# A change to a kernel

A Trainium2 kernel in raw Bass. Each change is traced through the code before it is run; then its result is given, and at the end why.

## The inputs

From the reference program:

~~~python
kernel_name = 'mk_seq_postln_d2_jaxref_r4_e9c903'
~~~

The reference program's inputs, by name, type and shape:

~~~text
L0_attn_x: float32 [8, 512, 256]
L0_attn_Wqkv: float32 [256, 768]
L0_attn_Wproj: float32 [256, 256]
L0_attn_bproj: float32 [256]
L0_attn_alpha: float32 [16]
L0_attn_beta: float32 [16]
L0_attn_gamma: float32 [16]
L0_attn_A: float32 [4, 32, 32]
L0_attn_Wphi1: float32 [4, 32, 16]
L0_attn_bphi1: float32 [4, 16]
L0_attn_Wphi2: float32 [4, 16, 4]
L0_attn_bphi2: float32 [4, 4]
L0_attn_Wpsi1: float32 [4, 32, 32]
L0_attn_bpsi1: float32 [4, 32]
L0_attn_ln_g: float32 [4, 32]
L0_attn_ln_b: float32 [4, 32]
L0_attn_Wpsi2: float32 [4, 32, 4]
L0_attn_bpsi2: float32 [4, 4]
L0_attn_mixing: float32 [4]
L0_attn_temp_scale: float32 []
L0_ffn_slot_query: float32 [1, 16, 256]
L0_ffn_d_Wq: float32 [256, 256]
L0_ffn_d_Wk: float32 [256, 256]
L0_ffn_d_Wv: float32 [256, 256]
L0_ffn_d_Wo: float32 [256, 256]
L0_ffn_d_bq: float32 [256]
L0_ffn_d_bk: float32 [256]
L0_ffn_d_bv: float32 [256]
L0_ffn_d_bo: float32 [256]
L0_ffn_c_Wq: float32 [256, 256]
L0_ffn_c_Wk: float32 [256, 256]
L0_ffn_c_Wv: float32 [256, 256]
L0_ffn_c_Wo: float32 [256, 256]
L0_ffn_c_bq: float32 [256]
L0_ffn_c_bk: float32 [256]
L0_ffn_c_bv: float32 [256]
L0_ffn_c_bo: float32 [256]
L0_ffn_e_ln_g: float32 [16, 256]
L0_ffn_e_ln_b: float32 [16, 256]
L0_ffn_e_W1: float32 [16, 256, 1024]
L0_ffn_e_b1: float32 [16, 1024]
L0_ffn_e_Wg: float32 [16, 256, 1024]
L0_ffn_e_bg: float32 [16, 1024]
L0_ffn_e_W2: float32 [16, 1024, 256]
L0_ffn_e_b2: float32 [16, 256]
L1_attn_Wq: float32 [256, 256]
L1_attn_Wk: float32 [256, 256]
L1_attn_Wv: float32 [256, 256]
L1_attn_Wo: float32 [256, 256]
L1_attn_gn_weight: float32 [256]
L1_attn_gn_bias: float32 [256]
L1_ffn_wqkv: float32 [2, 256, 1536]
L1_ffn_q_scale: float32 [2, 64]
L1_ffn_k_scale: float32 [2, 64]
L1_ffn_wo: float32 [2, 512, 256]
L1_ffn_ln_g: float32 [2, 256]
L1_ffn_ln_b: float32 [2, 256]
L1_ffn_w1: float32 [2, 256, 1364]
L1_ffn_b1: float32 [2, 1364]
L1_ffn_w2: float32 [2, 682, 256]
L1_ffn_b2: float32 [2, 256]
~~~

## The kernel

This version passes the check below. Parts that the changes do not touch are left out, as marked.

~~~python
import concourse.bass as bass
from concourse import mybir
from contextlib import ExitStack
F32 = mybir.dt.float32
BF16 = mybir.dt.bfloat16
ACT = mybir.ActivationFunctionType
ALU = mybir.AluOpType
AX = mybir.AxisListType
P = 128
SEQS, TOKENS, CH = 8, 512, 256
TILES = TOKENS // P
CHUNKS = CH // P
EPS = 1e-5
def split(ap, *sizes):
    names = "abcd"[:len(sizes)]
    return ap.rearrange(f"p ({' '.join(names)}) -> p {' '.join(names)}", **dict(zip(names, sizes)))
# ... lines 17 to 25 left out
    def wait_ge(self, sem, value):
        if isinstance(sem, str):
            value += self.continues.get(sem, ("", 0))[1] if value else 0
            sem = self.s[sem]
        if value > self.seen.get(id(sem), 0):
            self.seen[id(sem)] = value
            self.e.wait_ge(sem, value)
# ... lines 33 to 40 left out
        self.banks, self.place, self.uses, self.counts = banks, {u: n for n, u in enumerate(uses)}, uses, counts
    def bank(self, use):
        return self.banks[self.place[use] % len(self.banks)]
# ... lines 44 to 61 left out
def tasks1():
# ... lines 63 to 69 left out
    for k in range(SEQS):
# ... lines 71 to 76 left out
        if k:
# ... lines 78 to 85 left out
            if k + 1 < SEQS:
                at[4 * k + 4, 0].append(("apply", b, 0))
                at[4 * k + 4, 1].append(("turn0", b, 0))
                at[4 * k + 4, 3].append(("turn1", b, 0))
# ... lines 90 to 94 left out
MISC = ("qk", "v", "shift", "gate", "slot", "proj", "turn0", "turn1")
class Block1:
    SEMS = ["a_made_v", "a_made_p", "a_setup", "a_max", "a_exp", "a_av", "a_shift", "a_qk", "a_v", "a_proj", "a_put0", "a_put1", "a_gate", "a_e", "a_whole", "a_vr",
            "a_rows", "a_xTa", "a_m", "a_prep", "a_out", "a_scale", "a_x", "a_xTd", "a_cutv", "a_cutp", "a_gated", "a_inv", "a_stat", "a_rstd", "a_norm", "a_bias",
            "a_dve", "a_pool", "a_st0", "a_st1", "a_fetch0", "a_fetch1", "a_fetch2", "a_fetch3", "a_shl0", "a_shl1", "a_shl2", "a_shl3", "a_sho0", "a_sho1",
            "a_den_s", "a_den_l", "a_inv_s", "a_inv_l"]
    def layout1(self):
# ... lines 102 to 145 left out
        self.misc = Ring([7], uses, {
            "qk": ("a_whole", 2, 1, 1), "v": ("a_vr", 4, 1, 1), "shift": ("a_rows", 1, 1, 1), "gate": ("a_gated", 0, 1, 1), "slot": ("slot", 0, 0, 1),
            "proj": ("a_x", 4, 1, 1), "turn0": ("a_xTd", 1, 1, 1), "turn1": ("a_xTa", 1, 1, 1)})
# ... lines 149 to 156 left out
        before = None
# ... lines 158 to 189 left out
    def tensor1_values(self, e, w, u, t):
        s, b, g, k = self.s, u // 4, u % 4, u * TILES + t
        ex, v, bank = self.ex[k % 3], self.values[b % 2], self.psum[:, 5 + u % 2]
        w.wait_ge("a_e", 4 * k + 4)
        w.wait_ge("a_vr", 4 * b + 4)
# ... lines 195 to 199 left out
    def tensor1_task(self, e, w, kind, unit, index):
# ... lines 201 to 203 left out
        bank = self.psum[:, 7]
# ... lines 205 to 211 left out
        if kind == "qk":
# ... lines 213 to 215 left out
            for k in range(CHUNKS):
                i = e.matmul(bank, self.w1qkv[:, k, index, c * P:(c + 1) * P], self.xT[:, b, k, 1:], start=k == 0, stop=k == 1)
            i.then_inc(s["a_qk"], 1)
        elif kind == "v":
            w.wait_ge("x%d" % unit, 32)
            for k in range(CHUNKS):
                i = e.matmul(bank[:, 0:CH], self.xT[:, unit, k, 1 + index * P:1 + (index + 1) * P], self.w1qkv[:, k, 2], start=k == 0, stop=k == 1)
# ... lines 223 to 237 left out
        elif kind == "turn0" or kind == "turn1":
            c = 1 if kind == "turn1" else 0
            w.wait_ge("a_norm", unit + 1)
            for t in range(TILES):
                i = e.transpose(bank[:, t * P:(t + 1) * P], self.x_nat[:, unit, t, c * P:(c + 1) * P], self.ident)
# ... lines 243 to 260 left out
        s, S = self.s, self.S
# ... lines 262 to 288 left out
    def scalar1(self, e, w):
# ... lines 290 to 292 left out
        for u, t in self.steps1():
# ... lines 294 to 301 left out
            if t == 1 and 0 <= u + 1 < UNITS:
# ... lines 303 to 306 left out
                e.activation(self.rows16[n % 2][0:ROWS * UNIT], self.psum[0:ROWS * UNIT, 7], ACT.Copy).then_inc(s["a_rows"], 1)
# ... lines 308 to 314 left out
    def scalar1_task(self, e, w, kind, unit, index):
        s, S, bank = self.s, self.S, self.psum[:, 7]
        if kind == "qk":
# ... lines 318 to 324 left out
            if index == 0:
                w.wait_ge("a_setup", 1)
                e.activation(whole, bank, ACT.Copy, scale=self.alpha[:, unit % 2:unit % 2 + 1]).then_inc(s["a_whole"], 1)
            else:
                e.activation(whole, bank, ACT.Copy).then_inc(s["a_whole"], 1)
        elif kind == "v":
# ... lines 331 to 334 left out
            e.activation(self.values[unit % 2][:, index, :, 0:HD1], split(bank[:, 0:CH], H1, HD1), ACT.Copy).then_inc(s["a_vr"], 1)
        elif kind == "turn1":
            w.wait_ge("a_put1", unit + 1)
            e.activation(self.xT[:, unit, 1, 1:], bank, ACT.Copy).then_inc(s["a_xTa"], 1)
        elif kind == "slot" and index == 1:
            w.wait_ge("s_mm", 2)
            e.activation(self.meet.rearrange("p a b -> p (a b)"), bank, ACT.Copy).then_inc(s["s_met"], 1)
        elif kind == "gate":
            ax, hid, phi, psi, dev, sq, rs, pg, psi2 = self.g_area
            if index == 0:
                w.wait_ge("a_gate", 1)
                e.activation(ax[0:32], bank[0:32, 0:P], ACT.Copy).then_inc(s["a_gated"], 1)
# ... lines 347 to 356 left out
        s, S = self.s, self.S
# ... lines 358 to 384 left out
        before = None
# ... lines 386 to 426 left out
    def vector1_task(self, e, w, kind, unit, index):
        s, own, bank = self.s, self.own1, self.psum[:, 7]
# ... lines 429 to 441 left out
        elif kind == "proj":
            x = self.x_nat[:, unit, index]
            w.wait_ge("a_proj", 4 * unit + index + 1)
            w.wait_ge("a_bias", unit + 1)
            e.tensor_tensor(x, x, bank[:, 0:CH], ALU.add).then_inc(s["a_x"], 1)
        elif kind == "norm":
            self.stats_of(e, w, "a_x", [4 * unit + t + 1 for t in range(TILES)], self.norm1[unit % 2], self.x_nat[:, unit], s["a_stat"])
        elif kind == "apply":
            w.wait_ge("a_rstd", unit + 1)
            self.normalise(e, self.norm1[unit % 2], self.x_nat[:, unit], s["a_norm"])
        elif kind == "turn0":
            w.wait_ge("a_put0", unit + 1)
            e.tensor_copy(self.xT[:, unit, 0, 1:], bank).then_inc(s["a_xTd"], 1)
        elif kind == "gate":
            self.vector1_gate(e, w, index, bank)
        elif kind == "slot" and index == 0:
            head_of = split(self.S("head_of"), CHUNKS, 16)
            w.wait_ge("s_mm", 1)
            for f in range(CHUNKS):
                e.tensor_scalar(self.q_T[:, f], bank[:, f * 16:f * 16 + 16], self.S("d_bq")[:, f:f + 1], 0.25, ALU.add, ALU.mult).then_inc(own.up(), 1)
# ... lines 462 to 468 left out
    def cut1(self, e, w, own, done, half, side):
        s, n = self.s, 2 * half + side
        whole, left, part = self.whole[n % 2][:, 0:TOKENS], self.whole[n % 2][:, TOKENS:], self.parts[n % 2]
        w.wait_ge("a_whole", n + 1)
# ... lines 473 to 481 left out
    def vector1_gate(self, e, w, k, bank):
        s, S, own, gated = self.s, self.S, self.own1, self.s["a_gated"]
        ax, hid, phi, psi, dev, sq, rs, pg, psi2 = self.g_area
        if k == 0:
            for b in range(SEQS):
                w.wait_ge("x%d" % b, 32)
                e.tensor_reduce(self.g_mean[:, :, b], self.xT[:, b, :, 1:], AX.X, ALU.add).then_inc(own.up(), 1)
# ... lines 489 to 494 left out
        if k == 2:
            e.tensor_scalar(phi[0:16], bank[0:16, 0:P], S("a_bphi2")[0:16], None, ALU.add).then_inc(gated, 1)
        elif k == 3:
            e.tensor_copy(hid, bank[:, 0:P]).then_inc(gated, 1)
        elif k == 4:
            e.tensor_scalar(psi, bank[:, 0:P], S("a_bpsi1"), None, ALU.add).then_inc(gated, 1)
        elif k == 5:
            e.scalar_tensor_tensor(dev, bank[:, 0:P], -1.0 / 32, psi, ALU.mult, ALU.add).then_inc(gated, 1)
            w.wait_ge(gated, 7)
            e.tensor_tensor(sq, dev, dev, ALU.mult).then_inc(gated, 1)
        elif k == 6:
            e.tensor_scalar(rs, bank[:, 0:P], 1.0 / 32, EPS, ALU.mult, ALU.add).then_inc(gated, 1)
# ... lines 507 to 511 left out
            e.tensor_scalar(dev, dev, S("a_lng"), S("a_lnb"), ALU.mult, ALU.add).then_inc(gated, 1)
        elif k == 7:
            e.tensor_scalar(psi2[0:16], bank[0:16, 0:P], S("a_bpsi2")[0:16], None, ALU.add).then_inc(gated, 1)
# ... lines 515 to 518 left out
        elif k == 8:
            e.scalar_tensor_tensor(self.factor, split(bank[:, 0:32], 4, SEQS), 1.0, spread(S("a_gamma"), [P, 4, SEQS]), ALU.add, ALU.mult).then_inc(gated, 1)
# ... lines 521 to 537 left out
    def gpsimd1_task(self, e, w, kind, unit, index):
# ... lines 539 to 541 left out
        elif kind == "v" and index == 0:
            w.wait_ge("x%d" % unit, 32)
            w.wait_ge("l_small", 16)
            e.tensor_tensor(self.x_nat[:, unit], self.x_nat[:, unit], repeated(self.S("a_bproj"), TILES), ALU.add).then_inc(s["a_bias"], 1)
# ... lines 546 to 564 left out
    def sync1(self, e, w):
# ... lines 566 to 570 left out
        for u, t in self.steps1():
            if t == 1 and 0 <= u + 1 < UNITS:
                n = u + 1
                w.wait_ge("a_rows", n + 1)
# ... lines 575 to 616 left out
TAIL = [("apply", 6, 0), ("gather", 7, 0), ("turn0", 6, 0), ("turn1", 6, 0), ("s", 0, 0), ("s", 1, 0), ("inverse", 7, 0), ("s", 2, 0), ("scale", 7, 0), ("scale", 7, 1),
        ("proj", 7, 0), ("proj", 7, 1), ("s", 3, 0), ("proj", 7, 2), ("proj", 7, 3), ("norm", 7, 0), ("s", 4, 0), ("apply", 7, 0), ("s", 5, 0), ("turn0", 7, 0), ("turn1", 7, 0),
        ("s", 6, 0), ("s", 7, 0), ("s", 8, 0), ("s", 9, 0)]
class Block2:
    SEMS = ["l_slot", "l_dw", "l_cw", "l_eb", "s_mm", "s_blk", "s_met", "s_con", "s_sc", "s_turn", "s_take", "s_add", "s_neg", "s_norm", "s_gath", "s_exp", "s_aT", "s_bias",
            "h_mm", "h_v", "h_p", "h_hT", "h_zero", "q_mm", "q_x", "x_up", "x_act", "x_turn", "x_hidT", "x_down", "x_back", "x_mul", "x_out",
            "k_mm", "k_kv", "c_kb", "c_vb", "c_vo", "c_cp", "c_sc", "c_sub", "c_exp", "c_rden", "c_mul", "c_turn", "c_aT", "c_av", "c_x"]
    SEMS += ["l_e%d" % n for n in range(RING2)]
    CONTINUES = {"c_stat": ("a_stat", 8), "c_rstd": ("a_rstd", 8), "c_norm": ("a_rows", 32), "c_put0": ("a_put0", 8), "c_put1": ("a_put1", 8),
                 "c_xT0": ("a_whole", 32), "c_xT1": ("a_xTa", 8)}
# ... lines 627 to 657 left out
    def query(self, b):
        return self.xT[:, b - 1, :, 1:] if b else self.first_query
    def tensor2_slot(self, e, w, n):
# ... lines 661 to 665 left out
        for t in range(2):
            if a < SEQS:
                w.wait_ge("a_xTa", a + 1)
# ... lines 669 to 671 left out
                for k in range(CHUNKS):
                    i = e.matmul(ps[:, t], self.meet[:, k, t * P:(t + 1) * P], self.xT[:, a, k, 1:], start=k == 0, stop=k == 1)
# ... lines 674 to 683 left out
        if c >= 0:
# ... lines 685 to 688 left out
            for k in range(CHUNKS):
                for t in range(TILES):
                    i = e.matmul(ps[:, 4 + c % 2, k * 256:(k + 1) * 256], self.x_nat[:, c, t, k * P:(k + 1) * P], self.aT2[c % 2][:, t].rearrange("p t s -> p (t s)"),
                                 start=t == 0, stop=t == TILES - 1)
            i.then_inc(s["s_take"], 1)
    def tensor2_queries(self, e, w, units):
        for unit in units:
            b, f = QUERIES[unit]
            w.wait_ge("l_cw", 64)
            w.wait_ge("q_x", unit)
            for c in range(CHUNKS):
                i = e.matmul(self.psum[:, 7], self.W2["c_Wq"][:, c, f * P:(f + 1) * P], self.xT[:, b, c, 1:], start=c == 0, stop=c == 1)
            i.then_inc(self.s["q_mm"], 1)
    def tensor2(self, e, w):
# ... lines 703 to 783 left out
        for n in range(SEQS + 4):
# ... lines 785 to 794 left out
            if a < SEQS:
                w.wait_ge("c_kb", 1)
                w.wait_ge("q_x", 2 * SEQS)
# ... lines 798 to 817 left out
                            i = e.matmul(ps[:, 6 + pair, t * 256:(t + 1) * 256], self.p2[c % 2][:, 2 * pair + t, f], self.vo[c % 3][:, f], start=f == 0, stop=f == 1)
                    i.then_inc(s["c_av"], 1)
            if 0 <= d < SEQS:
                w.wait_ge("c_norm", d + 1)
                for k in range(CHUNKS):
                    bank = self.bank2(w, "turn%d" % k, d)
# ... lines 824 to 829 stand in the diff
    def bank2(self, w, kind, unit):
        uses = self.uses2
        place = uses.index((kind, unit))
        if place >= 2:
            kind, unit = uses[place - 2]
            w.wait_ge(*{"vo": ("c_cp", unit + 1), "pT0": ("c_aT", 2 * unit + 1), "pT1": ("c_aT", 2 * unit + 2), "turn0": ("c_xT0", unit + 1), "turn1": ("c_xT1", unit + 1)}[kind])
        return self.psum[:, 4 + place % 2]
    @property
    def uses2(self):
        uses = []
        for n in range(SEQS + 4):
            uses += [("pT0", n - 2), ("pT1", n - 2)] * (0 <= n - 2 < SEQS) + [("vo", n)] * (n < SEQS) + [("turn0", n - 4), ("turn1", n - 4)] * (0 <= n - 4)
        return uses
    def scalar2_slot(self, e, w, n):
        s, ps, a, b = self.s, self.psum, n, n - 1
        for t in range(2):
# ... lines 846 to 850 left out
            if 0 <= b < SEQS:
# ... lines 852 to 854 left out
                e.activation(self.aT2[b % 2][:, :, t], split(ps[:, 2 + t], TILES, P), ACT.Copy).then_inc(s["s_aT"], 1)
    def scalar2_queries(self, e, w, units):
        for unit in units:
            b, f = QUERIES[unit]
            w.wait_ge("q_mm", unit + 1)
            e.activation(self.query(b)[:, f], self.psum[:, 7], ACT.Identity, bias=self.S("c_bq")[:, f:f + 1]).then_inc(self.s["q_x"], 1)
    def scalar2(self, e, w):
# ... lines 862 to 864 left out
        for q in range(4):
# ... lines 866 to 872 left out
            for n in range(2):
# ... lines 874 to 876 left out
                e.activation(hidT[:, 4 * n:4 * n + 4], split(ps[:, 4 + n], 4, P), ACT.Copy).then_inc(s["x_hidT"], 1)
            self.scalar2_queries(e, w, self.queries_in(q, 2))
            self.scalar2_queries(e, w, self.queries_in(q, 3))
        for n in range(SEQS + 4):
            a, c, d, f = n, n - 2, n - 4, n - 3
            if 0 <= c < SEQS:
                if c >= 2:
                    w.wait_ge("c_av", 2 * (c - 1))
                for pair in range(2):
                    w.wait_ge("c_turn", 2 * c + pair + 1)
                    e.activation(self.p2[c % 2][:, 2 * pair:2 * pair + 2].rearrange("p a b c -> p (a b c)"), ps[:, self.place2("pT%d" % pair, c)], ACT.Copy).then_inc(s["c_aT"], 1)
            if a < SEQS:
# ... lines 889 to 891 left out
                e.activation(self.vo[a % 3].rearrange("p a b -> p (a b)"), ps[:, self.place2("vo", a)], ACT.Copy).then_inc(s["c_cp"], 1)
            if 0 <= f < SEQS:
                w.wait_ge("c_rstd", f + 1)
                small, x = self.norm2[f % 2], self.x_nat[:, f]
# ... lines 896 to 899 left out
                w.wait_ge("c_sub", a + 1)
                for half in range(2):
                    x = self.s2[a % 3][:, 512 * half:512 * half + 512]
                    i = e.activation(x, x, ACT.Exp)
                i.then_inc(s["c_exp"], 1)
            if 0 <= d < SEQS:
# ... lines 906 to 911 stand in the diff
        s, ps, a, c = self.s, self.psum, n, n - 2
        if n == 0:
            w.wait_ge("a_st0", 48 * 16)
            w.wait_ge("a_st1", 48 * 16)
        if a < SEQS:
            work = split(self.work2[a % 2][:, 0:1024], 2, TOKENS)
            st = self.work2[a % 2][:, 1024:]
            for t in range(2):
# ... lines 920 to 922 left out
                e.tensor_scalar(work[:, t], ps[:, t], self.const[:, t:t + 1], None, ALU.add).then_inc(s["s_add"], 1)
# ... lines 924 to 938 left out
    def vector2(self, e, w):
        s, S, ps, own = self.s, self.S, self.psum, self.own1
        o, h, tmp, st = self.o2, self.h2, self.tmp2, self.st2
        w.wait_ge("h_mm", 1)
        e.tensor_tensor(tmp, ps[:, 6, 0:256], S("d_bv"), ALU.add).then_inc(s["h_v"], 1)
# ... lines 944 to 947 left out
        e.tensor_tensor(o, ps[:, 0, 0:256], S("d_bo"), ALU.add).then_inc(own.up(), 1)
        w.wait_ge(own.sem, own.n)
        e.tensor_tensor(o, o, S("slot"), ALU.add).then_inc(s["h_v"], 1)
# ... lines 951 to 961 left out
        e.tensor_tensor(h, h, S("e_lnb"), ALU.add).then_inc(s["h_v"], 1)
# ... lines 963 to 968 left out
        for q in range(4):
# ... lines 970 to 976 left out
            for c in range(CHUNKS):
                out = split(self.oT[:, c], SEQS, SLOTS2)[:, :, 4 * q:4 * q + 4]
                i = e.tensor_tensor(out, out, split(split(ps[:, 6, 256:512], CHUNKS, P)[:, c], 4, 32)[:, :, 0:SEQS].rearrange("p j b -> p b j"), ALU.add)
            i.then_inc(s["x_out"], 1)
        w.wait_ge("x_out", 4)
        for c in range(CHUNKS):
            out = split(self.oT[:, c], SEQS, SLOTS2)
            i = e.tensor_tensor(out, out, repeated(split(S("e_b2T"), CHUNKS, SLOTS2)[:, c], SEQS), ALU.add)
        i.then_inc(s["x_out"], 1)
        for n, (bias, scale) in enumerate((("c_bk", 0.25), ("c_bv", 1.0))):
            w.wait_ge("k_mm", n + 1)
            for f in range(CHUNKS):
                i = e.tensor_scalar(self.kvT[:, n, f], ps[:, n, f * P:(f + 1) * P], S(bias)[:, f:f + 1], scale, ALU.add, ALU.mult)
# ... lines 990 to 995 left out
        for n in range(SEQS + 2):
            a, b, c = n, n - 1, n - 2
            if 0 <= b < SEQS:
                x, den, rden = self.s2[b % 3][:, 0:1024], self.s2[b % 3][:, 1088:1152], self.s2[b % 3][:, 1152:1216]
                w.wait_ge("c_exp", b + 1)
                e.tensor_reduce(den, split(x, 64, SLOTS2), AX.X, ALU.add).then_inc(own.up(), 1)
# ... lines 1002 to 1012 left out
            if 0 <= c < SEQS:
                for pair in range(2):
                    y = self.x_nat[:, c, 2 * pair:2 * pair + 2]
                    w.wait_ge("c_av", 2 * c + pair + 1)
                    w.wait_ge("s_bias", c + 1)
                    e.tensor_tensor(y, y, split(ps[:, 6 + pair], 2, 256), ALU.add).then_inc(s["c_x"], 1)
# ... lines 1019 to 1024 stand in the diff
            w.wait_ge("s_take", c + 1)
            e.tensor_tensor(self.x_nat[:, c], self.x_nat[:, c], repeated(self.S("c_bo"), TILES), ALU.add).then_inc(self.s["s_bias"], 1)
    def gpsimd2(self, e, w):
        s, st, own = self.s, self.st2, self.ownp1
        e.memset(self.padded, 0.0).then_inc(s["h_zero"], 1)
        w.wait_ge("h_p", 1)
        e.tensor_scalar(st[:, 9:10], st[:, 7:8], EPS, None, ALU.add).then_inc(s["h_p"], 1)
# ... lines 1032 to 1056 left out
    def sync2(self, e, w):
# ... lines 1058 to 1068 left out
        w.wait_ge("a_xTa", SEQS)
# ... lines 1070 to 1083 left out
        e.dma_start(self.ring2[o % RING2], self.dram[m][x]).then_inc(self.s["l_e%d" % (o % RING2)], 16)
H3, HD3 = 8, 32
SLOTS3 = SEQS + 3
class Block3:
    SEMS = ["l_r", "l_decay"]
    CONTINUES = {
        "r_pq": ("a_qk", 32), "r_nat": ("a_v", 32), "r_kt": ("a_exp", 512), "r_st": ("a_shift", 32), "r_own": ("a_av", 128), "r_y": ("a_max", 512), "r_stat": ("a_gate", 9),
# ... lines 1091 to 1097 stand in the diff
        self.wq3, self.wkv3, self.wo3 = split(ring.take(512), CHUNKS, CH), split(ring.take(1024), CHUNKS, 2 * CH), split(ring.take(512), CHUNKS, CH)
        self.decay3 = [split(ring.take(1024), CHUNKS, TOKENS) for _ in range(2)]
        low = Columns(self.arena, self.R, self.R + 8224)
        self.a3 = [split(low.take(4 * TOKENS), 4, TOKENS) for _ in range(2)]
        self.qk3 = [split(r.take(2048), 2, CHUNKS, TOKENS) for r in (ring, low)]
        nat = [r.take(2048) for r in (ring, low)]
        self.kn3, self.vn3 = ([split(n[:, at:at + 1024], TILES, CH) for n in nat] for at in (0, 1024))
# ... lines 1105 to 1108 left out
        self.norm3 = [few.take(64) for _ in range(2)]
        uses = []
        for n in range(SLOTS3):
            a, b, c, d = n < SEQS, 0 <= n - 1 < SEQS, 0 <= n - 2 < SEQS, 0 <= n - 3
            uses += [("q", n, 0), ("q", n, 1)] * a + [("st", n - 1, 0), ("st", n - 1, 1)] * b + [("turn0", n - 3, 0), ("turn1", n - 3, 0)] * d
            uses += [("k", n, 0), ("k", n, 1), ("nat", n, 0), ("nat", n, 1), ("kt", n, 0), ("kt", n, 1)] * a
            uses += [("wo", n - 2, 0), ("wo", n - 2, 1)] * c + [("stat", n - 1, 0), ("stat", n - 1, 1)] * b
        self.ring3 = Ring([0, 1], uses, {
# ... lines 1117 to 1155 stand in the diff
            w.wait_ge(*emptied)
        return self.psum[:, self.ring3.bank((kind, unit, index))]
    def tensor3_project(self, e, w, kind, b, g):
        w.wait_ge("c_xT0", b + 1)
        w.wait_ge("c_xT1", b + 1)
        bank = self.bank3(w, kind, b, g)
        weights = self.wq3 if kind == "q" else self.wkv3
        for c in range(CHUNKS):
            i = e.matmul(bank, weights[:, c, g * P:(g + 1) * P], self.xT[:, b, c, 1:], start=c == 0, stop=c == 1)
        i.then_inc(self.s["r_pq"], 1)
    def tensor3_values(self, e, w, b, pair):
        bank = self.bank3(w, "nat", b, pair)
        for n in range(2):
            for c in range(CHUNKS):
                at = 1 + (2 * pair + n) * P
                i = e.matmul(bank[:, n * CH:(n + 1) * CH], self.xT[:, b, c, at:at + P], self.wkv3[:, c, CH:], start=c == 0, stop=c == 1)
        i.then_inc(self.s["r_nat"], 1)
    def tensor3_keys(self, e, w, b, g):
        w.wait_ge("r_qk", 4 * b + 3 + g)
        bank = self.bank3(w, "kt", b, g)
        for t in range(TILES):
            i = e.transpose(bank[:, t * P:(t + 1) * P], self.qk3[b % 2][:, 1, g, t * P:(t + 1) * P], self.ident)
        i.then_inc(self.s["r_kt"], 1)
    def tensor3_state(self, e, w, b, g):
        kn, vn = self.kn3[b % 2], self.vn3[b % 2]
        w.wait_ge("r_kn", 2 * b + g + 1)
        w.wait_ge("r_vn", 2 * b + 2)
        bank = self.bank3(w, "st", b, g)
        for t in range(3):
            i = e.matmul(bank[:, t * P:(t + 1) * P], kn[:, t, g * P:(g + 1) * P], vn[:, t, g * P:(g + 1) * P], start=True, stop=True)
        i.then_inc(self.s["r_st"], 1)
    def tensor3_own(self, e, w, b, g):
        qk = self.qk3[b % 2]
        w.wait_ge("r_qk", 4 * b + 4)
        if b == 0 and g == 0:
            w.wait_ge("c_sub", SEQS)
            w.wait_ge("c_xT0", SEQS)
            w.wait_ge("c_aT", 2 * SEQS)
        else:
            w.wait_ge("r_a", 8 * b + 4 * g)
        for t in range(TILES):
            cols = slice(t * P, (t + 1) * P)
            for j in range(4):
                r = slice(32 * j, 32 * j + 32)
                i = e.matmul(self.psum[:, 2 + j, cols], qk[r, 1, g, cols], qk[r, 0, g, cols], start=True, stop=True)
        i.then_inc(self.s["r_own"], 1)
    def tensor3_y(self, e, w, b, g):
        qk, vn, a, s3, bank = self.qk3[b % 2], self.vn3[b % 2], self.a3[g], self.state3[g], self.psum[:, 6 + g]
        if b:
            w.wait_ge("r_yn", 2 * (b - 1) + g + 1)
        else:
            w.wait_ge("c_x", 2 * SEQS)
            w.wait_ge("c_xT1", SEQS)
        w.wait_ge("r_cum", 2 * b + g + 1)
        w.wait_ge("r_a", 8 * b + 4 * g + 4)
        for t in range(1, TILES):
            cols = slice(t * P, (t + 1) * P)
            e.matmul(bank[:, cols], s3[:, t - 1], qk[:, 0, g, cols], start=t == 1, stop=False, skip_group_check=True)
        for t in range(TILES):
            cols = slice(t * P, (t + 1) * P)
            for j in range(4):
                i = e.matmul(bank[32 * j:32 * j + 32, cols], vn[:, t, g * P + 32 * j:g * P + 32 * j + 32], a[:, j, cols],
                             start=False, stop=True, skip_group_check=True)
        i.then_inc(self.s["r_y"], 1)
    def tensor3_stat(self, e, w, b, g):
        w.wait_ge("r_sq", 2 * b + g + 1)
        bank = self.bank3(w, "stat", b, g)
        e.matmul(bank[:, 0:2], self.S("same_head32"), self.st3[g][:, 6:8], start=True, stop=True).then_inc(self.s["r_stat"], 1)
    def tensor3_out(self, e, w, b, pair):
        yn = self.yn3[b % 2]
        w.wait_ge("r_yn", 2 * b + 2)
        bank = self.bank3(w, "wo", b, pair)
        for t in range(2):
            n = 2 * pair + t
            for g in range(2):
                i = e.matmul(bank[:, t * CH:(t + 1) * CH], yn[:, g, n * P:(n + 1) * P], self.wo3[:, g], start=g == 0, stop=g == 1)
        i.then_inc(self.s["r_wo"], 1)
    def tensor3_turn(self, e, w, b):
        w.wait_ge("r_norm", b + 1)
        for c in range(CHUNKS):
            bank = self.bank3(w, "turn%d" % c, b, 0)
            for t in range(TILES):
# ... lines 1238 to 1291 stand in the diff
        w.wait_ge("l_decay", 32)
        if b >= 2:
            w.wait_ge("r_y", 2 * (b - 1))
        e.tensor_tensor(self.qk3[b % 2][:, side, g], self.psum[:, self.ring3.bank((kind, b, g))], self.decay3[side][:, g], ALU.mult).then_inc(self.s["r_qk"], 1)
    def vector3_state(self, e, w, b, g):
        w.wait_ge("r_st", 2 * b + g + 1)
        if b:
            w.wait_ge("r_y", 2 * (b - 1) + g + 1)
        e.tensor_tensor(self.state3[g], split(self.psum[:, self.ring3.bank(("st", b, g)), 0:3 * P], 3, P), repeated(self.S("same_head32"), 3), ALU.mult).then_inc(self.s["r_mask"], 1)
    def vector3_own(self, e, w, b, g):
        w.wait_ge("r_own", 2 * b + g + 1)
        if b:
            w.wait_ge("r_y", 2 * (b - 1) + g + 1)
        for j in range(4):
            e.tensor_tensor(split(self.a3[g][:, j], TILES, P), split(self.psum[:, 2 + j], TILES, P), repeated(self.S("causal"), TILES), ALU.mult).then_inc(self.s["r_a"], 1)
    def vector3_sums(self, e, w, b, g):
        own, st = self.own1, self.st3[g]
        w.wait_ge("r_y", 2 * b + g + 1)
        e.bn_stats(st[:, 0:6], self.psum[:, 6 + g]).then_inc(own.up(), 1)
        w.wait_ge(own.sem, own.n)
        e.bn_aggr(st[:, 6:8], st[:, 0:6]).then_inc(own.up(), 1)
        w.wait_ge(own.sem, own.n)
        e.scalar_tensor_tensor(st[:, 7:8], st[:, 6:7], st[:, 6:7], st[:, 7:8], ALU.mult, ALU.add).then_inc(self.s["r_sq"], 1)
    def vector3_mean(self, e, w, b, g):
        own, st = self.own1, self.st3[g]
        w.wait_ge("r_stat", 2 * b + g + 1)
        e.tensor_scalar(st[:, 8:10], self.psum[:, self.ring3.bank(("stat", b, g)), 0:2], 1.0 / HD3, None, ALU.mult).then_inc(self.s["r_mean"], 1)
        w.wait_ge("r_mean", 2 * b + g + 1)
        e.tensor_tensor(st[:, 10:11], st[:, 8:9], st[:, 8:9], ALU.mult).then_inc(own.up(), 1)
        w.wait_ge(own.sem, own.n)
        e.tensor_tensor(st[:, 11:12], st[:, 9:10], st[:, 10:11], ALU.subtract).then_inc(self.s["r_var"], 1)
    def vector3_normed(self, e, w, b, g):
        own, st, S = self.own1, self.st3[g], self.S
        w.wait_ge("r_rs", 2 * b + g + 1)
        e.tensor_tensor(st[:, 14:15], st[:, 12:13], S("r_gw")[:, g:g + 1], ALU.mult).then_inc(own.up(), 1)
        w.wait_ge(own.sem, own.n)
        e.tensor_tensor(st[:, 15:16], st[:, 8:9], st[:, 14:15], ALU.mult).then_inc(own.up(), 1)
        w.wait_ge(own.sem, own.n)
        e.tensor_tensor(st[:, 16:17], S("r_gb")[:, g:g + 1], st[:, 15:16], ALU.subtract).then_inc(own.up(), 1)
        w.wait_ge(own.sem, own.n)
        if b >= 2:
            w.wait_ge("r_wo", 2 * (b - 1))
        e.tensor_scalar(self.yn3[b % 2][:, g], self.psum[:, 6 + g], st[:, 14:15], st[:, 16:17], ALU.mult, ALU.add).then_inc(self.s["r_yn"], 1)
    def gpsimd3(self, e, w):
        for n in range(1, SLOTS3 - 1):
# ... lines 1337 to 1340 left out
            if c >= 0:
                w.wait_ge("r_sn", c + 1)
                self.rsqrt(e, w, self.norm3[c % 2], self.s["r_rstd"])
# ... lines 1344 to 1346 left out
    def gpsimd3_state(self, e, w, b, g):
        own, s3 = self.ownp1, self.state3[g]
        w.wait_ge("r_mask", 2 * b + g + 1)
        e.tensor_tensor(s3[:, 1], s3[:, 1], s3[:, 0], ALU.add).then_inc(own.up(), 1)
        w.wait_ge(own.sem, own.n)
        e.tensor_tensor(s3[:, 2], s3[:, 2], s3[:, 1], ALU.add).then_inc(self.s["r_cum"], 1)
    def gpsimd3_rsqrt(self, e, w, b, g):
        own, st = self.ownp1, self.st3[g]
        w.wait_ge("r_var", 2 * b + g + 1)
        e.tensor_scalar(st[:, 13:14], st[:, 11:12], EPS, None, ALU.add).then_inc(own.up(), 1)
# ... lines 1357 to 1384 left out
class Block4:
    SEMS = ["m_shifted", "l_wqk4", "l_wv4", "l_wo4", "l_w1", "l_w2", "l_rot", "t_qa", "t_rn", "m_hTa", "m_gelu", "m_half", "m_hp", "m_gate", "m_lin", "m_w2"]
    CONTINUES = {
        "t_qk": ("x_up", 16), "t_v": ("x_turn", 8), "t_turn": ("s_turn", 16), "t_sc": ("s_sc", 16), "t_pT": ("c_turn", 16), "t_av": ("c_av", 16), "t_wo": ("q_mm", 16),
        "m_back0": ("s_take", 8), "m_back1": ("c_sc", 8),
        "t_qp": ("c_exp", 8), "t_sq": ("s_exp", 16), "t_vn": ("a_vr", 48), "t_pTa": ("c_aT", 16), "t_o": ("c_cp", 8), "t_exp": ("x_act", 16), "m_yTa": ("x_hidT", 8),
# ... lines 1391 to 1449 left out
    def tensor4_project(self, e, w, i, side):
# ... lines 1451 to 1455 left out
        else:
            w.wait_ge("r_xTb", SEQS)
            w.wait_ge("r_xTa", SEQS)
        if i:
            w.wait_ge("t_rot", 2 * (i - 1) + side + 1)
        for c in range(CHUNKS):
            at = 1 - c + t * P
            k = e.matmul(self.psum[:, side], self.xT[:, b, c, at:at + P], self.wqkv4[:, c, side], start=c == 0, stop=c == 1)
        k.then_inc(self.s["t_qk"], 1)
    def tensor4_values(self, e, w, i):
# ... lines 1466 to 1471 left out
        for c in range(CHUNKS):
            at = 1 - c + t * P
            k = e.matmul(self.psum[:, 2], self.xT[:, b, c, at:at + P], self.wqkv4[:, c, 2], start=c == 0, stop=c == 1)
# ... lines 1475 to 1494 left out
        for pair in (2 * group, 2 * group + 1):
# ... lines 1496 to 1501 left out
        bank = split(self.psum[:, 3 + pair % 2], 2, 2, P)
# ... lines 1503 to 1526 left out
        for pair in range(PAIRS):
# ... lines 1528 to 1543 left out
        for pair in range(PAIRS):
# ... lines 1545 to 1558 left out
    def tensor4_mlp(self, e, w, slot, part):
        s = self.s
        for m, kind, index in mlp_pieces(slot, part):
# ... lines 1562 to 1578 left out
            if kind == "back":
                w.wait_ge("m_xw", 2 * m + 2)
                for t in range(TILES):
                    i = e.transpose(bank[:, t * P:(t + 1) * P], self.x_nat[:, b, t, index * P:(index + 1) * P], self.ident)
# ... lines 1583 to 1601 left out
    def scalar4(self, e, w):
        for n in range(SLOTS4):
# ... lines 1604 to 1622 left out
            if c is not None:
# ... lines 1624 to 1626 left out
                e.activation(self.o4[0], self.psum[:, 5], ACT.Copy).then_inc(self.s["t_o"], 1)
            self.scalar4_mlp(e, w, n, 4)
    def scalar4_divide(self, e, w, i):
        at, pr, rden = 0 if i % TILES else P, split(self.probs[i % 2][:, 0:2048], H4, 2 * P), self.probs[i % 2][:, 2064:2072]
        w.wait_ge("t_rden", i + 1)
        for pair in (1, 3):
            for h in (2 * pair, 2 * pair + 1):
                k = e.activation(pr[:, h, at:], pr[:, h, at:], ACT.Copy, scale=rden[:, h:h + 1])
            k.then_inc(self.s["t_pna"], 1)
    def scalar4_queries(self, e, w, i):
# ... lines 1637 to 1639 left out
        e.activation(self.qT[i % 2], split(self.psum[:, 3], PAIRS, P), ACT.Copy).then_inc(self.s["t_qp"], 1)
# ... lines 1641 to 1646 left out
    def scalar4_values(self, e, w, i):
# ... lines 1648 to 1650 left out
        e.activation(self.vn[i % 4], self.psum[:, 2], ACT.Copy).then_inc(self.s["t_vn"], 1)
# ... lines 1652 to 1659 left out
    def scalar4_weights(self, e, w, i, pair):
# ... lines 1661 to 1665 left out
        e.activation(self.pT[pair][:, :, at:], b4[:, :, at:], ACT.Copy).then_inc(self.s["t_pTa"], 1)
    def scalar4_mlp(self, e, w, slot, part):
        s, S = self.s, self.S
        for m, kind, index in mlp_pieces(slot, part):
# ... lines 1670 to 1673 left out
            if kind == "back" and index:
                w.wait_ge("m_back1", m + 1)
                e.activation(self.xT[:, b, 1, 1:], bank, ACT.Copy).then_inc(s["m_yTa"], 1)
# ... lines 1677 to 1685 left out
    def vector4(self, e, w):
        for n in range(SLOTS4):
# ... lines 1688 to 1707 left out
            if d is not None:
                x = self.x_nat[:, d // TILES % SEQS, d % TILES]
# ... lines 1710 to 1712 left out
                e.tensor_tensor(x, x, self.psum[:, 2, 0:CH], ALU.add).then_inc(self.s["t_x"], 1)
# ... lines 1714 to 1728 left out
        for pair in (0, 2):
# ... lines 1730 to 1732 left out
    def vector4_max(self, e, w, i, half):
# ... lines 1734 to 1739 left out
        for hh in range(2):
            bank = split(self.psum[:, 3 + hh], 2, 2 * P)
            for n in range(2):
                h = 4 * half + 2 * n + hh
                k = e.tensor_tensor_reduce(out=pr[:, h, at:], in0=bank[:, n, at:], in1=self.S("window_mask")[:, at:], scale=1.0, scalar=-3.4e38,
                                           op0=ALU.add, op1=ALU.max, accum_out=mx[:, h:h + 1])
# ... lines 1746 to 1750 left out
    def vector4_lengths(self, e, w, i):
        work = self.work4[i % 2]
        for side in range(2):
            w.wait_ge("t_sq", 2 * i + side + 1)
            k = e.tensor_reduce(work[:, 2048 + 8 * side:2056 + 8 * side], split(work[:, 1024 + 512 * side:1536 + 512 * side], H4, HD4), AX.X, ALU.add)
# ... lines 1756 to 1782 left out
    def vector4_mlp(self, e, w, slot, part):
        s, S, own = self.s, self.S, self.own1
        if part == 1:
            for m in range(MLPS):
                if slot == MLP_STEP * m + MLP_FIRST + 1:
                    w.wait_ge("m_rstd", m + 1)
                    self.normalise(e, self.norm4[0], split(self.hn, TILES, CH), s["m_norm"])
                if m >= SEQS and slot == MLP_STEP * m + MLP_FIRST + 7:
                    w.wait_ge("f_rstd", m - SEQS + 1)
                    self.normalise(e, self.norm4[1], self.x_nat[:, m - SEQS], s["f_norm"])
        for m, kind, index in mlp_pieces(slot, part):
            l, b = divmod(m, SEQS)
            if kind == "down":
                if index % 2:
                    pair = index // 2
                    x = self.x_nat[:, b, 2 * pair:2 * pair + 2]
                    w.wait_ge("m_w2", 4 * m + index + 1)
                    w.wait_ge("m_bias", m + 1)
                    e.tensor_tensor(x, x, split(self.bank4("down", m, 2 * pair), 2, CH), ALU.add).then_inc(s["m_xw"], 1)
                if index == 3 and l:
                    x = self.x_nat[:, b]
                    w.wait_ge("m_xw", 2 * m + 2)
                    w.wait_ge("x%d" % b, 64)
                    e.tensor_tensor(x, x, split(self.again, TILES, CH), ALU.add).then_inc(s["f_add"], 1)
                    self.stats_of(e, w, "f_add", [b + 1] * TILES, self.norm4[1], x, s["f_stat"])
                continue
            if kind == "shift":
                w.wait_ge("m_half", 2 * m + 2)
                self.stats_of(e, w, "m_shifted", [32 * (m + 1)] * TILES, self.norm4[0], split(self.hn, TILES, CH), s["m_stat"])
                continue
            bank = self.bank4(kind, m, index)
            if kind == "back" and not index:
                w.wait_ge("m_back0", m + 1)
                e.tensor_copy(self.xT[:, b, 0, 1:], bank).then_inc(s["m_yTd"], 1)
            elif kind == "hT" and not index:
                w.wait_ge("m_hp", 2 * m + 1)
                w.wait_ge("l_late", 16)
                e.tensor_scalar(self.hT[:, 0], bank, S(f"l_g{l}")[:, 0:1], S(f"l_b{l}")[:, 0:1], ALU.mult, ALU.add).then_inc(s["m_hTd"], 1)
            elif kind == "lin":
                w.wait_ge("m_lin", 6 * m + index + 1)
                w.wait_ge("m_gelu", 6 * m + index + 1)
                e.scalar_tensor_tensor(self.hidden[index], bank[:, 0:self.hidden[index].shape[1]], split(S(f"b_1{l}"), 2, HID_TILES)[:, 0, index:index + 1], self.hidden[index],
                                       ALU.add, ALU.mult).then_inc(s["m_hid"], 1)
    def gpsimd4(self, e, w):
        s, own = self.s, self.ownp1
        self.gpsimd4_rotary(e, w, 0)
        for n in range(SLOTS4):
            if n == TILES4 // 2 - 3:
                self.gpsimd4_rotary(e, w, 1)
            if n < TILES4:
# ... lines 1833 to 1841 left out
                for side in range(2):
                    x = work[:, 512 * side:512 * side + 512]
                    w.wait_ge("t_rot", 2 * n + side + 1)
                    e.tensor_tensor(x, x, work[:, 1024 + 512 * side:1536 + 512 * side], ALU.add).then_inc(s["t_qa"], 1)
# ... lines 1846 to 1852 left out
    def gpsimd4_mlp(self, e, w, slot):
        s = self.s
        for m in range(MLPS):
            l, b = divmod(m, SEQS)
            r = slot - MLP_STEP * m - MLP_FIRST
            x = self.x_nat[:, b]
# ... lines 1859 to 1866 left out
            elif r == 1:
# ... lines 1868 to 1870 left out
                e.tensor_tensor(x, x, repeated(self.S(f"b_2{l}"), TILES), ALU.add).then_inc(s["m_bias"], 1)
# ... lines 1872 to 1874 left out
    def sync4(self, e, w):
# ... lines 1876 to 1885 left out
        for b in range(SEQS):
            w.wait_ge("r_norm", b + 1)
            e.dma_start(self.kept_dram[b], self.x_nat[:, b].rearrange("p t c -> p (t c)")).then_inc(s["x%d" % b], 16)
# ... lines 1889 to 1916 left out
    def shift4(self, e, w, m):
        x, h, done = self.x_nat[:, m % SEQS, :, P:], split(self.hn, TILES, CH)[:, :, P:], self.s["m_shifted"]
# ... lines 1919 to 1923 left out
    def store4(self, e, w, b):
        w.wait_ge("f_norm", b + 1)
        e.dma_start(self.out[b].rearrange("(t p) c -> p t c", p=P), self.x_nat[:, b]).then_inc(self.s["x%d" % b], 16)
class Program(Block1, Block2, Block3, Block4):
# ... lines 1928 to 1940 left out
            self.psum = ctx.enter_context(nc.psum_tensor("banks", [P, 8, 512], F32))
# ... lines 1942 to 1949 left out
    def layout(self):
        r = Columns(self.arena, 0, self.COLUMNS)
        self.x_nat = split(r.take(SEQS * TILES * CH), SEQS, TILES, CH)
        self.xT = split(r.take(SEQS * CHUNKS * (TOKENS + 1)), SEQS, CHUNKS, TOKENS + 1)
# ... lines 1954 to 1983 left out
    def gpsimd(self, e, w):
        e.memset(self.xT[:, :, :, 0:1], 0.0).then_inc(self.s["edge"], 1)
# ... lines 1986 to 1991 left out
    def sync(self, e, w):
        s, d = self.s, self.dram
        xT = split(d["xT"], SEQS, CHUNKS, TOKENS)
# ... lines 1995 to 1997 left out
        for b in range(SEQS):
            e.dma_start(self.xT[:, b, :, 1:], xT[:, b]).then_inc(s["x%d" % b], 16)
            e.dma_start(self.x_nat[:, b], d["x"][b].rearrange("(t p) c -> p t c", p=P)).then_inc(s["x%d" % b], 16)
# ... lines 2001 to 2010 left out
    def stats_of(self, e, w, name, values, small, x, done):
        stats, mv, own = split(small[:, 0:24], TILES, 6), split(small[:, 24:32], TILES, 2), self.own1
        for t in range(TILES):
            w.wait_ge(name, values[t])
            e.bn_stats(stats[:, t], x[:, t]).then_inc(own.up(), 1)
        w.wait_ge(own.sem, own.n)
        for t in range(TILES):
            i = e.bn_aggr(mv[:, t], stats[:, t])
        i.then_inc(done, 1)
    def rsqrt(self, e, w, small, done):
        own, mv = self.ownp1, split(small[:, 24:32], TILES, 2)
        e.tensor_scalar(small[:, 36:40], mv[:, :, 1], EPS, None, ALU.add).then_inc(own.up(), 1)
        w.wait_ge(own.sem, own.n)
        e.tensor_tensor(small[:, 32:36], small[:, 36:40], self.half[:, 0:TILES], ALU.pow).then_inc(done, 1)
    def normalise(self, e, small, x, done):
        mv = split(small[:, 24:32], TILES, 2)
        for t in range(TILES):
            i = e.tensor_scalar(x[:, t], x[:, t], mv[:, t, 0:1], small[:, 32 + t:33 + t], ALU.subtract, ALU.mult)
        i.then_inc(done, 1)
# ... lines 2030 to 2077 left out
    I = {k: np.asarray(v) for k, v in inp.items()}
# ... lines 2079 to 2180 left out
~~~

## The check

Each version is built for the chip and then run in the instruction-level simulator with its race detector on. The run must end, and the outputs must be finite and agree with the reference within bounds. A version can fail by a data race, a semaphore race, a deadlock, NaN or inf, wrong values, a read of memory that it has not written, or a refusal by the build. The simulator fills memory that was never written with NaN and refuses most reads of bytes that still belong to an earlier tile. The race detector takes semaphore waits and drains, with what follows from them, as order. Queue order serves between TensorE's matmuls and transposes, except in the row-tile case below; on another engine it does not order a compute instruction's write after an earlier compute instruction's read, whatever the distance. It also counts as data races, when nothing orders them, two engines on one PSUM bank and 32-partition quadrant, reads included; two matmuls from different row tiles of one tiling mode into one bank and quadrant; and two Pool instructions in which different Q7 cores both read or both write the same 16 partitions, the cores being counted from each operand's start partition. A wait on an engine's compute instruction covers its earlier compute instructions. Most reads of SBUF or PSUM bytes last written under another tensor's name are refused, padding included.

## Change 1, to the kernel above

~~~diff
--- before.py
+++ after.py
@@ -824,6 +824,8 @@
                     for t in range(TILES):
                         i = e.transpose(bank[:, t * P:(t + 1) * P], self.x_nat[:, d, t, k * P:(k + 1) * P], self.ident)
                     i.then_inc(s["c_put%d" % k], 1)
+            if n == SEQS + 1:
+                self.tensor3_slot(e, w, 0)
     def queries_in(self, q, place):
         unit = 6 + 4 * q + place
         return (unit,) if unit < len(QUERIES) else ()
@@ -906,6 +908,8 @@
                 for k in range(CHUNKS):
                     w.wait_ge("c_put%d" % k, d + 1)
                     e.activation(self.xT[:, d, k, 1:], ps[:, self.place2("turn%d" % k, d)], ACT.Copy).then_inc(s["c_xT%d" % k], 1)
+            if n == SEQS + 1:
+                self.scalar3_slot(e, w, 0)
     def place2(self, kind, unit):
         return 4 + self.uses2.index((kind, unit)) % 2
     def vector2_slot(self, e, w, n):
@@ -1019,6 +1023,7 @@
                 if c >= 2:
                     w.wait_ge("c_norm", c - 1)
                 self.stats_of(e, w, "c_x", [2 * c + 1, 2 * c + 1, 2 * c + 2, 2 * c + 2], self.norm2[c % 2], self.x_nat[:, c], s["c_stat"])
+        self.vector3_slot(e, w, 0)
     def gpsimd2_slot(self, e, w, n):
         c = n - 2
         if c >= 0:
@@ -1091,7 +1096,7 @@
         "r_wo": ("a_proj", 32), "r_put0": ("a_put0", 16), "r_put1": ("a_put1", 16),
         "r_qk": ("a_m", 512), "r_mask": ("a_out", 32), "r_a": ("a_scale", 32), "r_sq": ("a_cutv", 4), "r_mean": ("a_inv", 8),
         "r_var": ("a_setup", 1), "r_yn": ("a_made_v", 8), "r_x": ("a_x", 32), "r_sn": ("a_stat", 16), "r_norm": ("a_norm", 8),
-        "r_vn": ("a_vr", 32), "r_kn": ("a_rows", 40), "r_xTa": ("a_xTa", 16), "r_xTb": ("a_whole", 40),
+        "r_vn": ("a_vr", 32), "r_kn": ("q_x", 16), "r_xTa": ("a_xTa", 16), "r_xTb": ("a_whole", 40),
         "r_cum": ("a_cutp", 28), "r_rs": ("a_bias", 8), "r_rstd": ("a_rstd", 16)}
     def layout3(self):
         ring = Columns(self.arena, self.ring2_at, self.R + 22336)
@@ -1117,39 +1122,41 @@
             "turn0": ("r_xTb", 1, 1, 1), "turn1": ("r_xTa", 1, 1, 1), "q": ("r_qk", 4, 1, 1), "k": ("r_qk", 4, 3, 1), "st": ("r_mask", 2, 1, 1),
             "nat": ("r_vn", 2, 1, 1), "kt": ("r_kn", 2, 1, 1), "stat": ("r_mean", 2, 1, 1), "wo": ("r_x", 2, 1, 1)})
     def tensor3(self, e, w):
+        for n in range(1, SLOTS3):
+            self.tensor3_slot(e, w, n)
+    def tensor3_slot(self, e, w, n):
         w.wait_ge("l_r", 48)
         w.wait_ge("c_sub", SEQS)
-        for n in range(SLOTS3):
-            a, b = n if n < SEQS else None, n - 1 if 0 <= n - 1 < SEQS else None
-            if a is not None:
-                self.tensor3_project(e, w, "q", a, 0)
-                self.tensor3_project(e, w, "q", a, 1)
-            if b is not None:
-                self.tensor3_state(e, w, b, 0)
-                self.tensor3_state(e, w, b, 1)
-                self.tensor3_own(e, w, b, 0)
-            if n >= 3:
-                self.tensor3_turn(e, w, n - 3)
-            if a is not None:
-                self.tensor3_project(e, w, "k", a, 0)
-                self.tensor3_project(e, w, "k", a, 1)
-            if b is not None:
-                self.tensor3_y(e, w, b, 0)
-                self.tensor3_own(e, w, b, 1)
-            if a is not None:
-                self.tensor3_values(e, w, a, 0)
-                self.tensor3_values(e, w, a, 1)
-            if b is not None:
-                self.tensor3_y(e, w, b, 1)
-            if a is not None:
-                self.tensor3_keys(e, w, a, 0)
-                self.tensor3_keys(e, w, a, 1)
-            if 0 <= n - 2 < SEQS:
-                self.tensor3_out(e, w, n - 2, 0)
-                self.tensor3_out(e, w, n - 2, 1)
-            if b is not None:
-                self.tensor3_stat(e, w, b, 0)
-                self.tensor3_stat(e, w, b, 1)
+        a, b = n if n < SEQS else None, n - 1 if 0 <= n - 1 < SEQS else None
+        if a is not None:
+            self.tensor3_project(e, w, "q", a, 0)
+            self.tensor3_project(e, w, "q", a, 1)
+        if b is not None:
+            self.tensor3_state(e, w, b, 0)
+            self.tensor3_state(e, w, b, 1)
+            self.tensor3_own(e, w, b, 0)
+        if n >= 3:
+            self.tensor3_turn(e, w, n - 3)
+        if a is not None:
+            self.tensor3_project(e, w, "k", a, 0)
+            self.tensor3_project(e, w, "k", a, 1)
+        if b is not None:
+            self.tensor3_y(e, w, b, 0)
+            self.tensor3_own(e, w, b, 1)
+        if a is not None:
+            self.tensor3_values(e, w, a, 0)
+            self.tensor3_values(e, w, a, 1)
+        if b is not None:
+            self.tensor3_y(e, w, b, 1)
+        if a is not None:
+            self.tensor3_keys(e, w, a, 0)
+            self.tensor3_keys(e, w, a, 1)
+        if 0 <= n - 2 < SEQS:
+            self.tensor3_out(e, w, n - 2, 0)
+            self.tensor3_out(e, w, n - 2, 1)
+        if b is not None:
+            self.tensor3_stat(e, w, b, 0)
+            self.tensor3_stat(e, w, b, 1)
     def bank3(self, w, kind, unit, index):
         emptied = self.ring3.emptied((kind, unit, index))
         if emptied:
@@ -1238,54 +1245,58 @@
                 i = e.transpose(bank[:, t * P:(t + 1) * P], self.x_nat[:, b, t, c * P:(c + 1) * P], self.ident)
             i.then_inc(self.s["r_put%d" % c], 1)
     def scalar3(self, e, w):
-        for n in range(SLOTS3):
-            if n >= 3:
-                b = n - 3
-                w.wait_ge("r_put0", b + 1)
-                e.activation(self.xT[:, b, 0, 1:], self.psum[:, self.ring3.bank(("turn0", b, 0))], ACT.Copy).then_inc(self.s["r_xTb"], 1)
-                w.wait_ge("r_put1", b + 1)
-                e.activation(self.xT[:, b, 1, 1:], self.psum[:, self.ring3.bank(("turn1", b, 0))], ACT.Copy).then_inc(self.s["r_xTa"], 1)
-            if n < SEQS:
-                if n >= 2:
-                    w.wait_ge("r_y", 2 * (n - 1))
-                for pair in range(2):
-                    w.wait_ge("r_nat", 2 * n + pair + 1)
-                    e.activation(self.vn3[n % 2][:, 2 * pair:2 * pair + 2], split(self.psum[:, self.ring3.bank(("nat", n, pair))], 2, CH), ACT.Copy).then_inc(self.s["r_vn"], 1)
-                for g in range(2):
-                    w.wait_ge("r_kt", 2 * n + g + 1)
-                    e.activation(self.kn3[n % 2][:, :, g * P:(g + 1) * P], split(self.psum[:, self.ring3.bank(("kt", n, g))], TILES, P), ACT.Copy).then_inc(self.s["r_kn"], 1)
+        for n in range(1, SLOTS3):
+            self.scalar3_slot(e, w, n)
+    def scalar3_slot(self, e, w, n):
+        if n >= 3:
+            b = n - 3
+            w.wait_ge("r_put0", b + 1)
+            e.activation(self.xT[:, b, 0, 1:], self.psum[:, self.ring3.bank(("turn0", b, 0))], ACT.Copy).then_inc(self.s["r_xTb"], 1)
+            w.wait_ge("r_put1", b + 1)
+            e.activation(self.xT[:, b, 1, 1:], self.psum[:, self.ring3.bank(("turn1", b, 0))], ACT.Copy).then_inc(self.s["r_xTa"], 1)
+        if n < SEQS:
+            if n >= 2:
+                w.wait_ge("r_y", 2 * (n - 1))
+            for pair in range(2):
+                w.wait_ge("r_nat", 2 * n + pair + 1)
+                e.activation(self.vn3[n % 2][:, 2 * pair:2 * pair + 2], split(self.psum[:, self.ring3.bank(("nat", n, pair))], 2, CH), ACT.Copy).then_inc(self.s["r_vn"], 1)
+            for g in range(2):
+                w.wait_ge("r_kt", 2 * n + g + 1)
+                e.activation(self.kn3[n % 2][:, :, g * P:(g + 1) * P], split(self.psum[:, self.ring3.bank(("kt", n, g))], TILES, P), ACT.Copy).then_inc(self.s["r_kn"], 1)
     def vector3(self, e, w):
-        for n in range(SLOTS3):
-            a, b, c = n if n < SEQS else None, n - 1 if 0 <= n - 1 < SEQS else None, n - 2 if 0 <= n - 2 < SEQS else None
-            if a is not None:
-                self.vector3_decay(e, w, "q", a, 0)
-                self.vector3_decay(e, w, "q", a, 1)
-            if c is not None:
-                self.vector3_normed(e, w, c, 0)
-                self.vector3_normed(e, w, c, 1)
-            if b is not None:
-                self.vector3_state(e, w, b, 0)
-                self.vector3_state(e, w, b, 1)
-                self.vector3_own(e, w, b, 0)
-            if a is not None:
-                self.vector3_decay(e, w, "k", a, 0)
-                self.vector3_decay(e, w, "k", a, 1)
-            if b is not None:
-                self.vector3_sums(e, w, b, 0)
-                self.vector3_own(e, w, b, 1)
-                self.vector3_sums(e, w, b, 1)
-            if c is not None:
-                for pair in range(2):
-                    x = self.x_nat[:, c, 2 * pair:2 * pair + 2]
-                    w.wait_ge("r_wo", 2 * c + pair + 1)
-                    e.tensor_tensor(x, x, split(self.psum[:, self.ring3.bank(("wo", c, pair))], 2, CH), ALU.add).then_inc(self.s["r_x"], 1)
-                self.stats_of(e, w, "r_x", [2 * c + 1, 2 * c + 1, 2 * c + 2, 2 * c + 2], self.norm3[c % 2], self.x_nat[:, c], self.s["r_sn"])
-            if b is not None:
-                self.vector3_mean(e, w, b, 0)
-                self.vector3_mean(e, w, b, 1)
-            if c is not None:
-                w.wait_ge("r_rstd", c + 1)
-                self.normalise(e, self.norm3[c % 2], self.x_nat[:, c], self.s["r_norm"])
+        for n in range(1, SLOTS3):
+            self.vector3_slot(e, w, n)
+    def vector3_slot(self, e, w, n):
+        a, b, c = n if n < SEQS else None, n - 1 if 0 <= n - 1 < SEQS else None, n - 2 if 0 <= n - 2 < SEQS else None
+        if a is not None:
+            self.vector3_decay(e, w, "q", a, 0)
+            self.vector3_decay(e, w, "q", a, 1)
+        if c is not None:
+            self.vector3_normed(e, w, c, 0)
+            self.vector3_normed(e, w, c, 1)
+        if b is not None:
+            self.vector3_state(e, w, b, 0)
+            self.vector3_state(e, w, b, 1)
+            self.vector3_own(e, w, b, 0)
+        if a is not None:
+            self.vector3_decay(e, w, "k", a, 0)
+            self.vector3_decay(e, w, "k", a, 1)
+        if b is not None:
+            self.vector3_sums(e, w, b, 0)
+            self.vector3_own(e, w, b, 1)
+            self.vector3_sums(e, w, b, 1)
+        if c is not None:
+            for pair in range(2):
+                x = self.x_nat[:, c, 2 * pair:2 * pair + 2]
+                w.wait_ge("r_wo", 2 * c + pair + 1)
+                e.tensor_tensor(x, x, split(self.psum[:, self.ring3.bank(("wo", c, pair))], 2, CH), ALU.add).then_inc(self.s["r_x"], 1)
+            self.stats_of(e, w, "r_x", [2 * c + 1, 2 * c + 1, 2 * c + 2, 2 * c + 2], self.norm3[c % 2], self.x_nat[:, c], self.s["r_sn"])
+        if b is not None:
+            self.vector3_mean(e, w, b, 0)
+            self.vector3_mean(e, w, b, 1)
+        if c is not None:
+            w.wait_ge("r_rstd", c + 1)
+            self.normalise(e, self.norm3[c % 2], self.x_nat[:, c], self.s["r_norm"])
     def vector3_decay(self, e, w, kind, b, g):
         side = 1 if kind == "k" else 0
         w.wait_ge("r_pq", 4 * b + 2 * side + g + 1)
~~~

### Trace

1. The diff, hunk by hunk.
- tensor2 loop: `tensor3_slot(e, w, 0)` is called at n == SEQS + 1 = 9. It touches banks 0 and 1, the ring-side tiles, xT[0], and r_pq, r_nat, r_kt.
- scalar2 loop: `scalar3_slot(e, w, 0)` is called at n == 9. It writes vn3[0] and kn3[0] and increments r_vn and r_kn.
- End of vector2: `vector3_slot(e, w, 0)` stands at loop level, after n = 0..9. It writes qk3[0] and increments r_qk.
- CONTINUES: r_kn moves from ("a_rows", 40) to ("q_x", 16).
- tensor3, scalar3 and vector3 become `range(1, SLOTS3)` loops over slot functions. The bodies are otherwise the same text.

2. What slot 0 runs. With n = 0, a = 0 and b is None, and the n >= 3 and n - 2 branches are off. TensorE does q0, q1, k0, k1, nat0, nat1, kt0, kt1. ScalarE skips its r_y wait and does two vn3 copies and two kn3 copies. VectorE does four decays. `state3`, `a3`, `st3`, `yn3` and banks 2 to 7 are not touched. The ring's uses list begins with the same eight entries in the same order, so the slot and the ring agree.

3. Are banks 0 and 1 free at TensorE n = 9? Scores are made only for a < SEQS, so the last are at n = 7. The slot first does `w.wait_ge("c_sub", SEQS)`, the eighth subtract, which precedes the Exp on `self.s2`. Exp works in SBUF (`e.activation(x, x, ACT.Exp)`). After n = 7 the printed work of Block2 uses banks 4 and 5 (pT, turn) and 6 and 7 (av). Code reading the scores is partly in left-out lines, but this same c_sub wait already guarded the first ring use. The remaining Block2 banks are disjoint from 0 and 1.

4. Is xT[0] ready, and is it still a query? `query(1)` is xT[0], read by the scores of a = 1 at n = 1. c_xT0 and c_xT1 for d = 0 overwrite it at n = 4. `tensor3_project` waits for `c_xT0` >= 1 and `c_xT1` >= 1, that is a_whole 33 and a_xTa 9. The scalar copies at n = 9 to 11 write xT[5], xT[6] and xT[7]. There is no overlap.

5. Which SBUF does slot 0 write while Block2 still runs? `self.qk3 = [... for r in (ring, low)]` and nat likewise put index 0 in ring and index 1 in low. The first Block3 writes are qk3[0], vn3[0] and kn3[0], all on the ring side, starting at `self.ring2_at`. wq3 and wkv3 are there too, guarded by l_r 48, and decay3 by l_decay 32. Block2's working tiles (s2, p2, vo) have layouts in left-out lines. Low would be the risky half. Its first write is qk3[1], by vector3_decay of b = 1 after r_pq 5. That matmul stays in slot 1, after all of tensor2, whose last turns wait for c_norm 8. So the low tiles keep their former order.

6. Can Block2's own semaphores be mixed with slot 0's? Slot 0 increments a_qk, a_v, a_exp, a_m and a_vr through the r_ names. Block2's CONTINUES uses a_stat, a_rstd, a_rows, a_put0, a_put1, a_whole and a_xTa. The one clash would have been a_rows, on which c_norm runs 33 to 40. At scalar n = 9, f = 6 makes 39, and f = 7 makes 40 only at n = 10. The new base removes it.

7. Is q_x at 16 when r_kn starts? `scalar2_queries` gives one increment per unit, and TensorE waits for `q_x` >= 2 * SEQS = 16 before the scores. ScalarE makes both q_x and r_kn, and its query calls come before the n loop. The first kn3 copy gives 17 and the second 18. Seven more sequences reach 32. `tensor3_state` with b = 0 waits for 17 and 18. Older waits on q_x ask at most 16 and are already met. The ring entry "kt": ("r_kn", 2, 1, 1) is a name, translated by `wait_ge`.

8. Does another name continue a_rows from 56 or q_x from 16? In the printed part of Block4's CONTINUES neither occurs; a_vr 48 does, and r_vn still ends there. The rest of that dictionary is left out, so nothing can be concluded from it.

9. Deadlock, TensorE at n = 9. Before the slot it does pT of c = 7, then av (c_av 16), then the turns of d = 5. These need c_norm 6 (scalar n = 8) and c_aT 15 and 16 (scalar n = 9, before its slot). `bank2` for turn0(5) looks back to pT0(7), c_aT 15. Slot 0 then needs c_sub 8 and l_r. k0 needs bank 0 emptied by r_qk 1.

10. VectorE reaches r_qk 1 after its own n = 9. That needs c_av 16 (issued before TensorE's slot), s_bias 8 (Pool after s_take), and c_norm 6. Nothing there asks for c_norm 7 or 8 or for a put of d >= 6. So the four decays follow: q0, q1, then k0, k1 after r_pq 3 and 4.

11. ScalarE at n = 9 does the aT copies, f = 6 (c_rstd 7, from the vector stats of c = 6), the copies of d = 5, then waits for r_nat 1. TensorE's nat0 needs r_qk 3, nat1 needs r_qk 4, kt0 needs r_vn 1, and kt1 needs r_vn 2. `tensor3_keys` needs r_qk 3 and 4. Each is given without ScalarE's n = 10. Then n = 10 and 11 go on: c_rstd 8, c_norm 8, puts 7 and 8. The chain ends.

12. Could the l_r or l_decay loads wait for c_norm 8 or a late c_xT? Their issue is in left-out lines. A wait of that kind would now close a cycle. The destination is the expert ring, free before the attention loop, so nothing printed calls for it.

13. Later slots. Slot 1 starts with r_pq 5 and bank 0 emptied by r_kn 1 (q_x 17). `tensor3_own` keeps c_sub 8, c_xT0 8 and c_aT 16 before banks 2 to 5. `tensor3_y` keeps c_x 16 and c_xT1 8 before banks 6 and 7. A middle trip, n = 4, has the same branches as before. In the last, n = 10, a and b are None in tensor3_slot, and only the turn of b = 7 runs. The l_r and c_sub waits repeated per slot are dropped by `seen`.

14. Same-engine hazards. `vector3_decay` reads PSUM and decay3 and writes fresh tiles. Its neighbour in front is the stats of c = 7, on other bytes. ScalarE's vn3 and kn3 copies share nothing with the c_xT copies around them.

15. Weighing. No printed line gives a fault. The riskiest new access is the write of banks 0 and 1 while Block2 is still draining, closed by `w.wait_ge("c_sub", SEQS)`. The shared counter is closed by q_x being complete at 16 on the same engine. What remains is hidden: a Block4 name on a_rows or q_x, or a late load wait. The forecast is a pass.

Verdict before the run: it passes the check (chance of passing: 80 in 100).

### Result

The version failed with a data race.

~~~text
PsumBankConflict: PSUM bank conflict (core 0): PE WRITE(banks) and the earlier Activation READ(banks) both use PSUM bank 5, partitions 0-31, and nothing orders them: the earlier instruction is Activation instruction #785 and engine PE is only synchronized with Activation instructions through #784.
Prior Instruction I-13669 : ACT Activation wait:S[a_put1]>=16 out=[dt.float32@arena_set+15888:[[53184, 128], [1, 512]]] in=[dt.float32@banks_set+2560:[[4096, 128], [1, 512]], 0, 1, 0] func=ActivationFunctionType.Copy  update:S[a_xTa]++1
Current Instruction I-4778 :  PE Matmult out=[dt.float32@banks_set+2560:[[4096, 128], [1, 128]]] in=[dt.float32@arena_set+5141680:[[53184, 32], [1, 128]], dt.float32@arena_set+5142704:[[53184, 32], [1, 128]]] start_tensor_calc=True stop_tensor_calc=True tile_size=(32, 128) tile_position=(96, 0) 
~~~

## Trying a fix

In the message PE is the writer: the (32, 128) tile at position (96, 0) is the `j` = 3 matmul of `tensor3_own`, into bank 5. The earlier reader is Activation #785, waiting for a_put1 >= 16 and raising a_xTa: the `turn1` copy of d = 7, `c_xT1` 8. `tensor3_own` waits for `c_xT0` 8, the copy just before (#784), but not for `c_xT1` 8. Formerly `r_kn` 1, awaited by `tensor3_state`, came after all of `scalar2`. The added `self.scalar3_slot(e, w, 0)` raises it at n = 9, before the copy of n = 11. The first own product needs a_xTa 16 before banks 2 to 5. The wait in `tensor3_y` comes too late for that; it covers banks 6 and 7. Moving the slot call would undo the overlap.

~~~diff
--- before.py
+++ after.py
@@ -1198,4 +1198,5 @@
             w.wait_ge("c_sub", SEQS)
             w.wait_ge("c_xT0", SEQS)
+            w.wait_ge("c_xT1", SEQS)
             w.wait_ge("c_aT", 2 * SEQS)
         else:
~~~

The wait for a_xTa 16 covers #785 and every earlier ScalarE instruction, so bank 5 is drained. It cannot close a cycle: both transposes of d = 7 are issued before slot 1, and ScalarE reaches n = 11 without `r_own`. `r_xTa` starts its counts later. What remains is hidden: another order once carried by the late `r_kn`, or a left-out name that continues a_rows or q_x. A pass is likely. Chance of passing: 82 in 100.

The patched version passed the check.

The run confirms that the single wait is enough for the check; the patched version was not run on a chip. The patch cures the fault, since a_xTa 16 is the completion of the bank 5 read itself. All three early slots and the `r_kn` base stay. Only the products into bank 5 need the wait. It stands in front of the loops, so the three products of `tensor3_own(0, 0)` issued before the first one into bank 5 now wait for that copy too.

## Why change 1 failed

The deciding rule is the check's: two engines on one PSUM bank and 32-partition quadrant need an order, reads included. The last `turn1` is entry 39 of `uses2` (16 pT, 8 vo, 16 turns), so it sits in bank 4 + 39 % 2 = 5. Before the change the first `r_kn` and `r_vn` protected it. The Trainium skill's PSUM page says that such a collision raises an error and garbles reads; a matmul landing first would also overwrite the data going to `xT[7]`. A chip is exposed to harm; not run.

The trace in hindsight. Step 13 went wrong: "`tensor3_own` keeps c_sub 8, c_xT0 8 and c_aT 16 before banks 2 to 5". It took unchanged waits for sufficient ones and never asked which one covers `turn1` in bank 5, though step 3 had placed the turns in banks 4 and 5. It noted c_xT1 8 only for banks 6 and 7.

Step 7 counted r_kn 17 and 18 but did not list what those waits used to prove: the end of `scalar2`.

Step 5's "keep their former order" is broader than what it shows: the order after TensorE stands, but the order after ScalarE's last two copies, those of d = 7, which r_kn also gave, is gone. Those copies touch no low tile, so no fault follows for the low tiles. Step 12's claim that the load destination was free leans on left-out layouts, though the pass of the patched version shows that no load wait closes a cycle. Step 15's "No printed line gives a fault" falls with step 13.

To carry over. When the first round of a phase is moved into the tail of the one before, list each wait on its counters that used to prove the producer's whole earlier tail. For every bank written next, name the last reader and the wait, or chain of waits, that covers that instruction or a later one of its engine.
